# A change to a kernel

A Trainium2 kernel in raw Bass. Each change is traced through the code before it is run; then its result is given, and at the end why.

## The inputs

From the reference program:

~~~python
kernel_name = 'mk_gnn_preln_d2_gnn_r8_310ea3'
~~~

The reference program's inputs, by name, type and shape:

~~~text
x: float32 [6250, 64]
src: int32 [206250]
dst: int32 [206250]
L0_gnn_W1: float32 [64, 128]
L0_gnn_b1: float32 [128]
L0_gnn_W2: float32 [128, 128]
L0_gnn_b2: float32 [128]
L0_gnn_W3: float32 [128, 128]
L0_gnn_b3: float32 [128]
L0_gnn_W4: float32 [128, 64]
L0_gnn_b4: float32 [64]
L1_gnn_WM1: float32 [64, 128]
L1_gnn_bM1: float32 [128]
L1_gnn_WM2: float32 [128, 128]
L1_gnn_bM2: float32 [128]
L1_gnn_WM3: float32 [128, 64]
L1_gnn_bM3: float32 [64]
L1_gnn_WU1: float32 [128, 128]
L1_gnn_bU1: float32 [128]
L1_gnn_WU2: float32 [128, 128]
L1_gnn_bU2: float32 [128]
L1_gnn_WU3: float32 [128, 64]
L1_gnn_bU3: float32 [64]
~~~

## The kernel

This version passes the check below. Parts that the changes do not touch are left out, as marked.

~~~python
import numpy as np
import concourse.bass as bass
from concourse import mybir
from contextlib import ExitStack
FP32 = mybir.dt.float32
BF16 = mybir.dt.bfloat16
I32 = mybir.dt.int32
I16 = mybir.dt.int16
FP32R = mybir.dt.float32r
FP16 = mybir.dt.float16
U16 = mybir.dt.uint16
U8 = mybir.dt.uint8
# ... lines 13 to 16 left out
P = 128
N = 6250
E = 206250
F = 64
H = 128
NW = -(-N // P)
NCH = -(-E // P)
EP = (NCH + 1) * P
NPIV = -(-NCH // P)
FAR = 64 * P
RUN = 64
# ... lines 28 to 34 stand in the diff
GROUP = 32
GROUPS = P // GROUP
HOT_RING = 5
CNT_RING = 3
# ... lines 39 to 43 left out
STEP = 4
SPANS = [(0, 2), (2, 6)] + [(w, min(w + 2 * STEP, NW)) for w in range(6, NW, 2 * STEP)]
PIECE = 7
# ... lines 47 to 53 stand in the diff
    def sb(self, name, shape, dt=FP32):
        return self.ctx.enter_context(self.nc.sbuf_tensor(f"{self.tag}_{name}", shape, dt))
    def ps(self, name, shape, dt=FP32):
        return self.ctx.enter_context(self.nc.psum_tensor(f"{self.tag}_{name}", shape, dt))
    def sem(self, name):
        return self.sems.enter_context(self.nc.semaphore(f"{self.tag}_{name}"))
# ... lines 60 to 64 left out
    return max(g for g, first in enumerate(FIRST_PAIR) if first <= u)
# ... lines 66 to 80 left out
def build(nc, sems, dram, a, xres, sums, keys, seen_sums, ident, load_rest):
    with Phase(nc, "build", sems) as ph:
        sb = ph.sb
# ... lines 84 to 90 stand in the diff
        node = sb("node", [P, NW])
        node_half = sb("node_half", [P, NW])
        grid_lo = sb("grid_lo", [P, P], BF16)
        grid_a = sb("grid_a", [P, NA], BF16)
        ones = sb("ones", [P, P])
# ... lines 96 to 98 left out
        small_b = sb("small_b", [P, P], BF16)
# ... lines 100 to 110 left out
        rows = sb("rows", [P, NW, P], I16)
# ... lines 112 to 127 left out
        ps_out = [ph.ps(f"ps_out{i}", [P, 2, 256]) for i in range(2)]
# ... lines 129 to 167 left out
        with nc.Block() as block:
            @block.sync
            def _(sp):
# ... lines 171 to 179 left out
                for i in range(A_RING):
                    sp.wait_ge(stored[i], 16 * PIECES * len(range(i, NU, A_RING)))
            @block.gpsimd
            def _(pool):
# ... lines 184 to 186 left out
                nc.gpsimd.memset(ones[:, :], 1.0).then_inc(consts, 1)
# ... lines 188 to 190 left out
                nc.gpsimd.iota(grid_lo[:, :], [[1, P]], 0, 0, **kw).then_inc(consts, 1)
                nc.gpsimd.iota(grid_a[:, :], [[1, NA]], 0, 0, **kw).then_inc(consts, 1)
# ... lines 193 to 199 stand in the diff
                                                     bass.IndirectOffsetOnAxis(ap=row_i[:, w:w + 1], axis=0)
                                                     ).then_inc(rows_early if early else rows_in[g], 16)
                def gather_edges(g, lo, hi):
                    pool.wait_ge(starts_known, g + 1)
                    for w in range(lo, hi):
                        nc.gpsimd.indirect_dma_start(edges[:, w, :, :].rearrange("p e k -> p (e k)"), None, a["edges"],
                                                     bass.IndirectOffsetOnAxis(ap=start_i[:, w:w + 1], axis=0)
                                                     ).then_inc(edges_in[g], 16)
# ... lines 208 to 217 stand in the diff
                gather_rows(2, half, SPANS[2][1])
                gather_edges(2, *SPANS[2])
                for t in range(base(NU)):
                    for g in range(2, len(SPANS)):
                        lo, hi = SPANS[g]
# ... lines 223 to 232 left out
            def _(dve):
                v = nc.vector
                done = [0]
                def link(ins):
                    done[0] += 1
                    ins.then_inc(links, 1)
                    dve.wait_ge(links, done[0])
# ... lines 240 to 279 left out
                def match(hot, grid, k, width, u, c, n):
                    shape = [P, n, width // 2, 2]
# ... lines 282 to 350 left out
                for u in range(1, NU):
                    if u > 1:
                        chunk_hots(u, 0, P)
                    for q in range(GROUPS):
# ... lines 355 to 359 left out
                        for g in range(2, len(SPANS)):
                            if (u, q) == (FIRST_PAIR[g] - 1, 0):
                                find_keys(g)
                            if g >= 3 and (u, q) == (FIRST_PAIR[g] - 3, 0):
                                find_starts(g)
# ... lines 365 to 371 stand in the diff
                    act.wait_ge(counted, b + 1)
                    if u >= KEY_RING:
                        act.wait_ge(hot_ready, GROUPS * (u - KEY_RING + 1))
                    nc.scalar.activation(keys_t[:, u % KEY_RING, :, :, :], ps_key[b % CNT_RING][:, :, :, None].broadcast_to([P, 2, P, 2]),
                                         ACT.Identity).then_inc(keys_copied, 1)
                def copy_counts(u, k):
                    b = base(u) + k
                    if k == 0 and u >= A_RING:
                        act.wait_ge(stored[u % A_RING], 16 * PIECES * (u // A_RING))
# ... lines 381 to 442 left out
            def _(pe):
                def turn_keys(u, bank):
                    pe.wait_ge(keyed, group_of(u) + 1)
                    for k in range(2):
                        last = nc.tensor.transpose(ps_key[bank][:, k, :], keys[:, k, 2 * u:2 * u + 2, :].rearrange("p w e -> p (w e)"),
                                                   ident_b[:, :])
                    return last
                def count(u, k):
# ... lines 451 to 458 left out
                    for odd in range(2):
                        kind = (BF16, FP16)[odd]
                        for j, c in enumerate(d[odd::2]):
# ... lines 462 to 464 left out
                            for t in range(both(u)):
                                e = slice(t * RUN, (t + 1) * RUN)
                                last = nc.tensor.matmul(ps_cnt[b % CNT_RING][:, t, j * NW:(j + 1) * NW],
                                                        hot_lo[s % HOT_RING][e, c % GROUP, :].bitcast(kind),
                                                        hot_a[u % 2][e, c, 0:NW].bitcast(kind),
                                                        start=(c == d[0]), stop=(c == d[-1]))
                    last.then_inc(counted, 1)
# ... lines 472 to 478 stand in the diff
                                pe.wait_ge(part2, PIECES)
                                pe.wait_ge(tags, 5)
                            if u >= 2:
# ... lines 482 to 490 stand in the diff
                pe.wait_ge(piv_hot, 1)
                for j in range(NPIV):
                    last = nc.tensor.matmul(ps_hist, piv_lo[:, j, :], piv_hi[:, j, :], start=(j == 0), stop=(j == NPIV - 1))
                last.then_inc(hist_out, 1)
                pe.wait_ge(hist_ready, 1)
                nc.tensor.matmul(ps_row, tri[:, :], hist[:, :], start=True, stop=False)
                nc.tensor.matmul(ps_row, ones[:, :], hist_sum[:, :], start=False, stop=True).then_inc(ranked, 1)
                pe.wait_ge(consts, 9)
                turn_keys(0, 2).then_inc(first_turned, 1)
                def take_off(q, w, parts, last):
# ... lines 501 to 503 left out
                    ins.then_inc(last, 1)
# ... lines 505 to 514 left out
                for q, w in enumerate(sevenths):
# ... lines 516 to 518 left out
                    pe.wait_ge(part1, min(PIECES, q + PIECES - 1))
# ... lines 520 to 529 left out
                use(NU - 1, 0, both(NU - 1) * (NW + 1))
def counts_of(pattern):
    table, seen = [], {}
    for engine in pattern:
        seen[engine] = seen.get(engine, 0) + 1
        table.append((engine, seen[engine]))
    return table
RAW_RING = 4
WIDE_RING = 3
AHEAD = 2
EXPAND = counts_of([("dve", "act")[(e % PIECES) % 2] if e else "pool" for e in range(2 * BLOCKS * PIECES)])
def windows(b):
    return slice(4 * b, min(4 * b + 4, NW))
def columns(b):
    return slice(4 * b * P, min(4 * b + 4, NW) * P)
def net(nc, sems, dram, xres, sums, hT, keys, seen_sums, ident, W, Bc, left, out):
# ... lines 546 to 552 stand in the diff
        xT = sb("xT", [P, 512])
        h1_parts = sb("h1_parts", [P, 512], FP32R)
        wm_high = sb("wm_high", [P, H], I32)
        wm = [sb(f"wm{i}", [P, H], FP32R) for i in range(2)]
        hid = [sb(f"hid{i}", [P, 512]) for i in range(3)]
        high = sb("high", [P, 4, H], I32)
        mid = sb("mid", [P, 4, F])
        h1 = sb("h1", [P, 4, F])
        squares = sb("squares", [P, 4, F])
# ... lines 562 to 567 stand in the diff
        tally = sb("tally", [P, 4, NW])
        totals = sb("totals", [P, 2])
# ... lines 570 to 586 stand in the diff
            ph.sem("norm_" + n) for n in ("sum", "mean", "centre", "square", "sqsum", "root", "inverse", "done"))
        h1_high, h1_split, wm_ready = (ph.sem("p1_" + n) for n in ("h1_high", "h1_split", "wm_ready"))
        turned1, h1_copied, product_m1, relu_m1, product_m2, relu_m2, out_m3, y_ready, y_high, y_split = (
            ph.sem("p1_" + n) for n in ("turned", "h1_copied", "product_m1", "relu_m1", "product_m2", "relu_m2", "out_m3",
                                        "y_ready", "y_high", "y_split"))
# ... lines 592 to 598 stand in the diff
        checks = ph.sem("check_steps")
# ... lines 600 to 602 left out
        check_out = ph.sem("check_out")
        def pieces(number):
            return range(number * BLOCKS * PIECES, (number + 1) * BLOCKS * PIECES)
        chain = pieces(1)[1:PIECES]
# ... lines 607 to 612 stand in the diff
                eng.wait_ge(used, e - WIDE_RING + 1)
            n = nb(e)
            return issue(expanded[e % WIDE_RING][:, 0:n, :, :].rearrange("p w a d -> p (w a d)"),
                         raw[e % RAW_RING][:, 0:n, :, :].rearrange("p w a d -> p (w a d)"))
        def store(sp, b):
            w = windows(b)
            sp.wait_ge(r_ready, b + 1)
            sp.dma_start(out[:, w.start * F:w.stop * F].rearrange("p (w f) -> p w f", f=F), xres[:, w, :]).then_inc(stored, 16)
        with nc.Block() as block:
            @block.sync
            def _(sp):
                for e in range(2 * BLOCKS * PIECES):
                    if e >= RAW_RING:
                        engine, n = EXPAND[e - RAW_RING]
                        sp.wait_ge(grown[engine], n)
# ... lines 628 to 636 left out
                sp.wait_ge(stored, 16 * BLOCKS)
            @block.gpsimd
            def _(pool):
                nc.gpsimd.memset(ones[:, :], 1.0).then_inc(check_consts, 1)
                nc.gpsimd.iota(node[:, :], [[P, NW]], TAG, 1, allow_small_or_imprecise_dtypes=True).then_inc(check_consts, 1)
                done = [0]
                def link(ins):
# ... lines 644 to 651 stand in the diff
                    link(nc.gpsimd.tensor_scalar(source, keys[:, 1, w, :], 0.0, None, ALU.is_ge))
                    link(nc.gpsimd.tensor_tensor(inside, source, inside, ALU.mult))
                    link(nc.gpsimd.tensor_scalar(source, keys[:, 1, w, :], float(P), None, ALU.mult))
                    link(nc.gpsimd.tensor_tensor(source, source, keys[:, 0, w, :], ALU.add))
                    link(nc.gpsimd.tensor_tensor(source, source, inside, ALU.mult))
                    for half in (32, 16, 8, 4, 2):
                        link(nc.gpsimd.tensor_tensor(tagged[:, :, :, 0:half], tagged[:, :, :, 0:half], tagged[:, :, :, half:2 * half],
# ... lines 659 to 664 stand in the diff
                def grow(e):
                    expand(dve, v.tensor_copy, e).then_inc(grown["dve"], 1)
                v.memset(eps[:, :], 1e-5).then_inc(eps_set, 1)
                def split_weights():
                    twice = W["L1_gnn_WM1_twice"]
                    v.tensor_scalar(wm_high[:, :], twice[:, :].bitcast(I32), -4096, None, ALU.bitwise_and).then_inc(wm_ready, 1)
# ... lines 671 to 698 stand in the diff
                        n = w.stop - w.start
                        wide = [P, n, F]
                        def st(k):
                            return stats[:, k, 0:n, None].broadcast_to(wide)
                        if i == 0:
                            dve.wait_ge(used, PIECES * (b + 1))
                            if b:
# ... lines 706 to 714 stand in the diff
                                dve.wait_ge(y_split, b)
                            v.tensor_tensor(mid[:, 0:n, :], ps_f[:, 0:n, :], Bc["L0_gnn_b4"][:, None, :].broadcast_to(wide),
                                            ALU.add).then_inc(x1_half, 1)
                            dve.wait_ge(x1_half, b + 1)
                            v.tensor_tensor(xres[:, w, :], xres[:, w, :], mid[:, 0:n, :], ALU.add).then_inc(x1_ready, 1)
                            dve.wait_ge(x1_ready, b + 1)
                            v.tensor_reduce(stats[:, 0, 0:n], xres[:, w, :], AX.X, ALU.add).then_inc(n_sum, 1)
                            dve.wait_ge(n_sum, b + 1)
                            v.tensor_scalar(stats[:, 1, 0:n], stats[:, 0, 0:n], 1.0 / F, None, ALU.mult).then_inc(n_mean, 1)
# ... lines 724 to 726 left out
                            v.tensor_tensor(h1[:, 0:n, :], xres[:, w, :], st(1), ALU.subtract).then_inc(n_centre, 1)
                        if i == 2:
                            dve.wait_ge(n_square, b + 1)
                            v.tensor_reduce(stats[:, 2, 0:n], squares[:, 0:n, :], AX.X, ALU.add).then_inc(n_sqsum, 1)
# ... lines 731 to 783 left out
                def compare():
                    dve.wait_ge(tallied, PIECES)
                    dve.wait_ge(check_consts, 2)
                    v.scalar_tensor_tensor(tally[:, 2, :], tally[:, 0, :], float(TAG), tally[:, 1, :], ALU.mult, ALU.add).then_inc(checks, 1)
                    dve.wait_ge(checks, 1)
                    v.tensor_tensor(tally[:, 3, :], tally[:, 2, :], node[:, :], ALU.add).then_inc(checks, 1)
                    v.tensor_reduce(totals[:, 0:1], tally[:, 0, :], AX.X, ALU.add).then_inc(checks, 1)
                    dve.wait_ge(checks, 3)
                    v.tensor_tensor(tally[:, 2, :], tally[:, 3, :], seen_sums[:, :, 0], ALU.not_equal).then_inc(checks, 1)
                    dve.wait_ge(checks, 4)
                    v.tensor_reduce(totals[:, 1:2], tally[:, 2, :], AX.X, ALU.add).then_inc(checked, 1)
                def flag_rest():
                    dve.wait_ge(check_out, 1)
                    v.tensor_scalar(wrong[:, :], ps_check[0:1, 0:1], float(E), None, ALU.not_equal).then_inc(checks, 1)
                    dve.wait_ge(checks, 5)
                    v.scalar_tensor_tensor(left[:, :], ps_check[0:1, 1:2], 0.0, wrong[:, :], ALU.is_gt, ALU.max).then_inc(checks, 1)
                    dve.wait_ge(checks, 6)
                for e in [*pieces(0), *pieces(1)]:
                    if e + AHEAD < pieces(1).stop and EXPAND[e + AHEAD][0] == "dve" and e not in chain:
                        grow(e + AHEAD)
                    if e == 3:
                        split_weights()
                    if e == 2 * PIECES + 6:
                        compare()
                    if e == 4 * PIECES:
                        flag_rest()
                    b, i = e // PIECES - 1, e % PIECES
                    if b < BLOCKS:
                        stage1(b, i)
                    else:
                        stage2(b - BLOCKS, i)
                    if e == pieces(1)[PIECES - 1]:
# ... lines 816 to 821 left out
            def _(act):
                def grow(e):
                    expand(act, lambda to, x: nc.scalar.activation(to, x, ACT.Identity), e).then_inc(grown["act"], 1)
# ... lines 825 to 846 stand in the diff
                    w = windows(b)
                    n = w.stop - w.start
                    if i == 0:
                        act.wait_ge(product3, b + 1)
                        relu(hid[0][:, 0:n * P], ps_m[:, 0:n * P], "L0_gnn_b3", relu3)
# ... lines 852 to 874 left out
                for e in [*pieces(0), *pieces(1)]:
# ... lines 876 to 882 left out
                    if e in chain and EXPAND[e + AHEAD][0] == "act":
                        grow(e + AHEAD)
                for i in range(PIECES):
                    stage2(BLOCKS - 1, i)
            @block.tensor
# ... lines 888 to 931 stand in the diff
                    for k in range(PIECE):
                        c = i * PIECE + k
                        for ps, lo in ((ps_hi, 0), (ps_lo, H)):
                            last = nc.tensor.matmul(ps[(b + 1) % 2][:, 0:n * P], first[:, c, lo:lo + H],
                                                    expanded[e % WIDE_RING][:, 0:n, k, :], start=(c == 0), stop=(c == NW - 1))
                    last.then_inc(used, 1)
                def use2(e):
                    b, i = (e // PIECES) % BLOCKS, e % PIECES
                    engine, count = EXPAND[e]
                    pe.wait_ge(grown[engine], count)
                    if i == 0 and b < 2:
                        pe.wait_ge(x_ready, BLOCKS - 1 + b)
                    if i == 0 and b >= 2:
                        pe.wait_ge(z_ready, b - 1)
                    if b == 0:
                        pe.wait_ge(y_split, BLOCKS if i == PIECES - 1 else BLOCKS - 2)
                    n = nb(e)
                    for k in range(PIECE):
                        c = i * PIECE + k
                        last = nc.tensor.matmul(ps_hi[b % 2][:, 0:n * P], second[:, c, :], expanded[e % WIDE_RING][:, 0:n, k, :],
                                                start=(c == 0), stop=(c == NW - 1))
                    last.then_inc(used, 1)
                def stage1(b, i):
                    if 0 <= b < BLOCKS:
                        w = windows(b)
                        n = w.stop - w.start
                        if i == 0:
                            pe.wait_ge(x_ready, b + 1)
                            if b:
                                pe.wait_ge(relu_m2, b)
                            mm(ps_m[:, 0:n * P], W["L0_gnn_W3"][:, :], xT[:, 0:n * P]).then_inc(product3, 1)
                        if i == 1:
                            pe.wait_ge(relu3, b + 1)
                            if b:
                                pe.wait_ge(y_ready, b)
                            for j in range(n):
                                last = mm(ps_f[:, j, :], hid[0][:, j * P:(j + 1) * P], W["L0_gnn_W4"][:, :])
# ... lines 969 to 975 stand in the diff
                            pe.wait_ge(n_done, b + 1)
                            if b:
                                pe.wait_ge(h1_copied, b)
                            for j in range(n):
                                last = nc.tensor.transpose(ps_t[0:F, j * P:(j + 1) * P], h1[:, j, :], ident[:, :])
                            last.then_inc(turned1, 1)
                        if i == 5:
                            pe.wait_ge(h1_split, b + 1)
                            for k in range(2):
                                last = nc.tensor.matmul(ps_m[:, 0:n * P], wm[k][:, :], h1_parts[:, 0:n * P], start=(k == 0), stop=(k == 1))
                            last.then_inc(product_m1, 1)
                        if i == 6:
                            pe.wait_ge(relu_m1, b + 1)
                            mm(ps_m[:, 0:n * P], W["L1_gnn_WM2"][:, :], hid[1][:, 0:n * P]).then_inc(product_m2, 1)
                    if i == 0 and 0 <= b - 1 < BLOCKS:
# ... lines 991 to 995 left out
                        for j in range(n):
                            last = mm(ps_f[:, j, :], hid[2][:, j * P:(j + 1) * P], W["L1_gnn_WM3"][:, :])
                        last.then_inc(out_m3, 1)
                def stage2(b, i):
# ... lines 1000 to 1011 left out
                    if i == 6:
# ... lines 1013 to 1015 left out
                        for j in range(n):
                            last = mm(ps_f[:, j, :], hid[1][:, j * P:(j + 1) * P], W["L1_gnn_WU3"][:, :])
# ... lines 1018 to 1032 left out
def general(nc, sems, a, ident, W, Bc, left, out):
    with Phase(nc, "any", sems) as ph:
        sb = ph.sb
# ... lines 1036 to 1039 left out
        parts64 = parts[:, :, :, :].rearrange("p w t f -> p (w t f)")[:, 0:NW * 3 * F].rearrange(
# ... lines 1041 to 1054 left out
        xT = sb("xT", [P, P])
        hid = [sb(f"hid{i}", [P, P]) for i in range(2)]
        ps_message = ph.ps("ps_message", [P, 3 * H])
        ps_out = [ph.ps(f"ps_out{i}", [P, 3 * H]) for i in range(2)]
        ps_t = ph.ps("ps_t", [P, P])
# ... lines 1060 to 1067 left out
        mlp_ready, turned, xt_ready, product, relued, last_out, finished = (
            ph.sem("mlp_" + n) for n in ("ready", "turned", "xt_ready", "product", "relued", "last_out", "finished"))
        h64, z64 = feat[:, :, 0:F], feat[:, :, F:H]
        sums = [(parts64, F, h64, True), (parts[:, :, :, :], H, feat[:, :, :], True), (parts64, F, z64, False)]
# ... lines 1072 to 1081 left out
        with nc.Block() as block:
# ... lines 1083 to 1107 left out
                def link(ins):
                    done[0] += 1
                    ins.then_inc(links, 1)
                    dve.wait_ge(links, done[0])
# ... lines 1112 to 1165 left out
                            link(v.tensor_tensor(rest[:, w, :], ps_f[:, 0:wide], Bc["L0_gnn_b2r"][:, :], ALU.add))
# ... lines 1167 to 1219 left out
            def _(pe):
                def add_columns(k):
                    p, width, acc, with_self = sums[k]
                    with pe.Fori(0, NCH) as i:
                        pe.wait_ge(hot_ready, i * 2 + (2 * k * NCH + 2))
                        for c in range(NW):
                            last = nc.tensor.matmul(parted(ps_message[:, 0:3 * width], width), src_hot[:, c, :], p[:, c, :, :],
# ... lines 1227 to 1233 left out
                def network(k):
                    h, width, hidden, last, wide = nets[k]
# ... lines 1236 to 1255 left out
_INS = ["x", "src", "dst",
# ... lines 1257 to 1259 left out
def gnn(nc, a, out):
    with ExitStack() as ctx:
        def sb(name, shape, dt=FP32):
            return ctx.enter_context(nc.sbuf_tensor(name, shape, dt))
        dram = {"counts": nc.dram_tensor("edge_counts", [PIECES, P, NW, PIECE * P], U8).ap()}
        left = sb("left", [1, 1], I32)
        ident = sb("identity", [P, P])
        xres = sb("xres", [P, NW, F])
        hT = sb("hT", [P, NW * P])
        sums = hT[:, NW * (P - FX):NW * P].rearrange("p (w f) -> p w f", f=FX)
        keys = sb("keys", [P, 2, 2 * NU, RUN], BF16)
# ... lines 1271 to 1288 stand in the diff
            def _(pool):
                kw = dict(allow_small_or_imprecise_dtypes=True)
# ... lines 1291 to 1293 left out
            def _(dve):
                dve.wait_ge(idx, 2)
                nc.vector.tensor_scalar(ident[:, :], ramp[:, :], lane[:, 0:1], None, ALU.is_equal).then_inc(idx, 1)
                dve.wait_ge(idx, 3)
        def load_rest(sp):
            def row(name):
                w = a[name].shape[0]
# ... lines 1301 to 1310 stand in the diff
                    sp.dma_start(Bc[name][:, :], a[name].rearrange("(f o) -> f o", o=1)).then_inc(loaded, 16)
            sp.dma_start(Bc["L0_gnn_b2r"][:, :], row("L0_gnn_b2")).then_inc(loaded, 16)
            sp.wait_ge(loaded, 16 * loads)
        build(nc, ctx, dram, a, xres, sums, keys, seen_sums, ident, load_rest)
        net(nc, ctx, dram, xres, sums, hT, keys, seen_sums, ident, W, Bc, left, out)
# ... lines 1316 to 1337 left out
~~~

## The check

Each version is built for the chip and then run in the instruction-level simulator with its race detector on. The run must end, and the outputs must be finite and agree with the reference within bounds. A version can fail by a data race, a semaphore race, a deadlock, NaN or inf, wrong values, a read of memory that it has not written, or a refusal by the build. The simulator fills memory that was never written with NaN and refuses most reads of bytes that still belong to an earlier tile. The race detector takes semaphore waits and drains, with what follows from them, as order. Queue order serves between TensorE's matmuls and transposes, except in the row-tile case below; on another engine it does not order a compute instruction's write after an earlier compute instruction's read, whatever the distance. It also counts as data races, when nothing orders them, two engines on one PSUM bank and 32-partition quadrant, reads included; two matmuls from different row tiles of one tiling mode into one bank and quadrant; and two Pool instructions in which different Q7 cores both read or both write the same 16 partitions, the cores being counted from each operand's start partition. A wait on an engine's compute instruction covers its earlier compute instructions. Most reads of SBUF or PSUM bytes last written under another tensor's name are refused, padding included.

## Change 1, to the kernel above

~~~diff
--- before.py
+++ after.py
@@ -28,7 +28,8 @@
 NU = -(-NW // 2)
 NA = NW + NW % 2
 FX = F + 1
-FXP = 196
+FT = F + 2
+FXP = 3 * FT
 TAG = 8192
 SMALLEST = 2.0 ** -9
 FP16_OF_BF16_ONE = 1.875
@@ -47,7 +48,7 @@
 PIECES = NW // PIECE
 BLOCKS = -(-NW // 4)
 FIRST_PAIR = [lo // 2 for lo, hi in SPANS]
-assert NW <= 49 and 2 * P * NU < FAR and NW % PIECE == 0
+assert 4 * 512 <= NW * (P - FX) and NW <= 49 and 2 * P * NU < FAR and NW % PIECE == 0
 class Phase:
     def __init__(self, nc, tag, sems):
         self.nc, self.tag, self.ctx, self.sems = nc, tag, ExitStack(), sems
@@ -84,7 +85,8 @@
         h64 = sums[:, :, 0:F]
         xin = xres[:, :, :]
         parts_pad = sb("parts_pad", [P, NW, FXP], BF16)
-        parts64 = parts_pad[:, :, 0:3 * FX].rearrange("p w (t f) -> p w t f", f=FX)
+        parts66 = parts_pad[:, :, :].rearrange("p w (t f) -> p w t f", f=FT)
+        parts64 = parts66[:, :, :, 1:F + 1]
         ramp = sb("ramp", [P, P])
         part = sb("part", [P, 1])
         node64 = sb("node64", [P, NW])
@@ -193,7 +195,7 @@
                 nc.gpsimd.memset(keys[:, :, NW:2 * NU, :], -1.0).then_inc(consts, 1)
                 nc.gpsimd.iota(tag_parts[:, 0, :], [[0, NW]], 0, 1, **kw).then_inc(tags, 1)
                 nc.gpsimd.iota(tag_parts[:, 1, :], [[P, NW]], TAG, 0, **kw).then_inc(tags, 1)
-                nc.gpsimd.memset(parts64[:, :, 2, F:FX], 0.0).then_inc(tags, 1)
+                nc.gpsimd.memset(parts66[:, :, 2, 0:FT:F + 1], 0.0).then_inc(tags, 1)
                 def gather_rows(g, lo, hi, early=False):
                     for w in range(lo, hi):
                         nc.gpsimd.indirect_dma_start(rows[:, w, :], None, a["dst_rows"],
@@ -208,10 +210,11 @@
                 pool.wait_ge(rows_known, 1)
                 gather_rows(0, *SPANS[0])
                 gather_rows(1, *SPANS[1])
+                gather_edges(0, *SPANS[0])
                 pool.wait_ge(tags, 3)
                 for t in range(2):
-                    nc.gpsimd.tensor_scalar(parts64[:, :, t, F], tag_parts[:, t, :], 1 / SMALLEST, None, ALU.mult).then_inc(tags, 1)
-                gather_edges(0, *SPANS[0])
+                    nc.gpsimd.tensor_scalar(parts66[:, :, t, 0:FT:F + 1], tag_parts[:, t, :, None].broadcast_to([P, NW, 2]), 1 / SMALLEST,
+                                            None, ALU.mult).then_inc(tags, 1)
                 half = SPANS[2][0] + STEP
                 gather_rows(2, SPANS[2][0], half, early=True)
                 gather_edges(1, *SPANS[1])
@@ -365,7 +368,8 @@
                 for u in range(NU - 3, NU):
                     total_pair(u)
                 dve.wait_ge(totalled, NU)
-                link(v.tensor_copy(seen_sums[:, :, :], sums[:, :, F:FX]))
+                v.tensor_copy(seen_sums[:, 0:NW:2, :], sums[:, 0:NW:2, 0:1])
+                link(v.tensor_copy(seen_sums[:, 1:NW:2, :], sums[:, 1:NW:2, F:FX]))
             @block.scalar
             def _(act):
                 def copy_keys(u, b):
@@ -472,7 +476,8 @@
                 def use(u, lo, hi):
                     for t in range(lo, hi):
                         w, c = 2 * u + t // (NW + 1), t % (NW + 1)
-                        to = ps_out[u % 2][:, w % 2, 0:3 * FX]
+                        to = ps_out[u % 2][:, w % 2, 0:3 * FX].rearrange("p (t f) -> p t f", f=FX)
+                        with_check = slice(w % 2, w % 2 + FX)
                         if t == 0:
                             pe.wait_ge(copied, base(u + 1))
                             if u == 0:
@@ -482,9 +487,9 @@
                                 pe.wait_ge(totalled, u - 1)
                         if c < NW:
                             last = nc.tensor.matmul(to, cnts[u % A_RING][:, w % 2, c, :],
-                                                    parts_pad[:, c, 0:3 * FX], start=(c == 0), stop=False)
+                                                    parts66[:, c, :, with_check], start=(c == 0), stop=False)
                         else:
-                            last = nc.tensor.matmul(to, small_b[:, :], parts_pad[:, w, 0:3 * FX],
+                            last = nc.tensor.matmul(to, small_b[:, :], parts66[:, w, :, with_check],
                                                     start=False, stop=True)
                         if c == NW:
                             last.then_inc(summed_out, 1)
@@ -546,7 +551,7 @@
     with Phase(nc, "net", sems) as ph:
         sb = ph.sb
         first = sb("first", [P, NW, 2 * H], FP32R)
-        h0 = sums[:, :, 0:F]
+        flat_sums = sums.rearrange("p w f -> p (w f)")
         second = sb("second", [P, NW, 2 * F], FP32R)
         raw = [sb(f"raw{i}", [P, 4, PIECE, P], U8) for i in range(RAW_RING)]
         expanded = [sb(f"wide{i}", [P, 4, PIECE, P], FP32R) for i in range(WIDE_RING)]
@@ -562,6 +567,8 @@
         stats = sb("stats", [P, 5, 4])
         eps = sb("eps", [P, 1])
         high_f = high[:, :, :].bitcast(FP32)
+        biased = [hT[:, i * 512:(i + 1) * 512].rearrange("p (w f) -> p w f", f=H) for i in range(2)]
+        cut = [hT[:, (2 + i) * 512:(3 + i) * 512].rearrange("p (w f) -> p w f", f=H) for i in range(2)]
         ones = sb("ones", [P, P])
         node = sb("node", [P, NW])
         tagged = sb("tagged", [P, 2, PIECE, RUN])
@@ -570,17 +577,20 @@
         wrong = sb("wrong", [1, 1])
         ps_hi = [ph.ps(f"ps_hi{i}", [P, 512]) for i in range(2)]
         ps_lo = [ph.ps(f"ps_lo{i}", [P, 512]) for i in range(2)]
-        ps_m = ph.ps("ps_m", [P, 512])
-        ps_t = ph.ps("ps_t", [P, 512])
+        ps_mt = ph.ps("ps_mt", [P, 2, 512])
+        ps_m, ps_t = ps_mt[:, 0, :], ps_mt[:, 1, :]
         ps_ft = ph.ps("ps_ft", [P, 512])
+        ps_check = ph.ps("ps_check", [P, 512])
         ps_f = ps_ft[:, 0:4 * F].rearrange("p (w f) -> p w f", f=F)
-        ps_in = (ps_t, ps_ft)
-        ps_check = ph.ps("ps_check", [P, 2])
+        ps_mid = (ps_hi[0], ps_lo[0])
+        ps_in = (ps_ft, ps_check)
         raw_in = [ph.sem(f"raw_in{i}") for i in range(RAW_RING)]
         grown = {e: ph.sem(f"grown_by_{e}") for e in ("act", "dve", "pool")}
         used = ph.sem("piece_used")
-        turned, xt_ready, product_a, relu_a, product_b, relu_b, back_out, split_done = (
-            ph.sem("mlp0_" + n) for n in ("turned", "xt_ready", "product_a", "relu_a", "product_b", "relu_b", "back_out", "split_done"))
+        turned, xt_ready, product_a, relu_a, product_b, biased_ready, cut_ready, high_done, split_done = (
+            ph.sem("mlp0_" + n) for n in ("turned", "xt_ready", "product_a", "relu_a", "product_b", "biased", "cut", "high_done",
+                                          "split_done"))
+        own_added = ph.sem("p1_own_added")
         x_half, x_ready, product3, relu3, out4, x1_half, x1_ready = (
             ph.sem("p1_" + n) for n in ("x_half", "x_ready", "product3", "relu3", "out4", "x1_half", "x1_ready"))
         n_sum, n_mean, n_centre, n_square, n_sqsum, n_root, n_inv, n_done = (
@@ -592,7 +602,6 @@
         z_half, z_ready, product_u1, relu_u1, product_u2, relu_u2, out_u3, r_half, r_ready = (
             ph.sem("p2_" + n) for n in ("z_half", "z_ready", "product_u1", "relu_u1", "product_u2", "relu_u2", "out_u3",
                                         "r_half", "r_ready"))
-        high_ready = ph.sem("high_ready")
         eps_set = ph.sem("eps_set")
         stored = ph.sem("result_stored")
         check_consts = ph.sem("check_constants")
@@ -607,6 +616,20 @@
         def nb(e):
             b = (e // PIECES) % BLOCKS
             return min(4, NW - 4 * b)
+        def halves(b):
+            n = windows(b).stop - windows(b).start
+            return n - n // 2, n // 2
+        def features_of(w, rows):
+            return flat_sums[:, w * FX + 1:w * FX + 1 + rows]
+        def half(b):
+            return slice(2 * P * (b % 2), 2 * P * (b % 2 + 1))
+        def slot(b, j):
+            at = (j % 2) * halves(b)[0] + j // 2
+            return slice(at * P, (at + 1) * P)
+        def own_tiles(e):
+            b, i = e // PIECES, e % PIECES
+            return [(j, (4 * b + j) % PIECE) for j in range(nb(e)) if (4 * b + j) // PIECE == i]
+        own_pieces = [e for e in pieces(0) if own_tiles(e)]
         def expand(eng, issue, e):
             eng.wait_ge(raw_in[e % RAW_RING], 16 * (e // RAW_RING + 1))
             if e >= WIDE_RING:
@@ -644,8 +667,17 @@
                     done[0] += 1
                     ins.then_inc(pool_steps, 1)
                     pool.wait_ge(pool_steps, done[0])
-                expand(pool, nc.gpsimd.tensor_copy, 0).then_inc(grown["pool"], 1)
-                for i in range(PIECES):
+                def add_own(b):
+                    for e in pieces(0)[b * PIECES:(b + 1) * PIECES]:
+                        if e not in own_pieces:
+                            continue
+                        engine, count = EXPAND[e]
+                        pool.wait_ge(grown[engine], count)
+                        for j, k in own_tiles(e):
+                            tile = expanded[e % WIDE_RING][:, j, k, :]
+                            last = nc.gpsimd.tensor_tensor(tile, tile, ident[:, :], ALU.add)
+                        last.then_inc(own_added, 1)
+                def tally_keys(i):
                     w = slice(i * PIECE, (i + 1) * PIECE)
                     inside, source = tagged[:, 0, :, :], tagged[:, 1, :, :]
                     nc.gpsimd.tensor_scalar(inside, keys[:, 1, w, :], float(NW), None, ALU.is_lt)
@@ -659,6 +691,16 @@
                                                      ALU.add))
                     nc.gpsimd.tensor_tensor(tally[:, 0:2, w], tagged[:, :, :, 0], tagged[:, :, :, 1], ALU.add).then_inc(tallied, 1)
                     pool.wait_ge(tallied, i + 1)
+                expand(pool, nc.gpsimd.tensor_copy, 0).then_inc(grown["pool"], 1)
+                for i in range(PIECES + 1):
+                    if i >= 4:
+                        add_own(i - 3)
+                    elif i == 0:
+                        add_own(0)
+                    if i < PIECES:
+                        tally_keys(i)
+                for b in range(5, BLOCKS):
+                    add_own(b)
             @block.vector
             def _(dve):
                 v = nc.vector
@@ -671,28 +713,29 @@
                     dve.wait_ge(wm_ready, 1)
                     v.tensor_copy(wm[0][:, :], wm_high[:, :].bitcast(FP32)).then_inc(wm_ready, 1)
                     v.tensor_tensor(wm[1][:, :], twice[:, :], wm_high[:, :].bitcast(FP32), ALU.subtract).then_inc(wm_ready, 1)
-                def copy0(b):
-                    n = (windows(b).stop - windows(b).start) * P
-                    dve.wait_ge(turned, b + 1)
-                    if b:
-                        dve.wait_ge(product_a, b)
-                    v.tensor_copy(xT[0:F, 0:n], ps_in[b % 2][0:F, 0:n]).then_inc(xt_ready, 1)
+                def bias0(b):
+                    n = windows(b).stop - windows(b).start
+                    dve.wait_ge(product_b, b + 1)
+                    if b >= 2:
+                        dve.wait_ge(split_done, b - 1)
+                    v.tensor_tensor(biased[b % 2][:, 0:n, :], ps_mid[b % 2][:, 0:n * P].rearrange("p (w f) -> p w f", f=H),
+                                    Bc["L0_gnn_b2r"][:, None, :].broadcast_to([P, n, H]), ALU.add).then_inc(biased_ready, 1)
+                    dve.wait_ge(biased_ready, b + 1)
+                    if b >= 2:
+                        dve.wait_ge(high_done, b - 1)
+                    v.tensor_scalar(cut[b % 2][:, 0:n, :].bitcast(I32), biased[b % 2][:, 0:n, :].bitcast(I32), -4096, None,
+                                    ALU.bitwise_and).then_inc(cut_ready, 1)
                 def split0(b):
                     w = windows(b)
                     n = w.stop - w.start
-                    ps = ps_lo[b % 2][:, 0:n * P].rearrange("p (w f) -> p w f", f=P)
-                    dve.wait_ge(back_out, b + 1)
-                    if b:
-                        dve.wait_ge(split_done, b)
-                    v.tensor_scalar(high[:, 0:n, :], ps.bitcast(I32), -4096, None, ALU.bitwise_and).then_inc(high_ready, 1)
-                    dve.wait_ge(high_ready, b + 1)
-                    v.tensor_copy(first[:, w, 0:H], high_f[:, 0:n, :])
-                    v.tensor_tensor(first[:, w, H:2 * H], ps, high_f[:, 0:n, :], ALU.subtract).then_inc(split_done, 1)
-                for s in range(BLOCKS + 3):
+                    dve.wait_ge(high_done, b + 1)
+                    v.scalar_tensor_tensor(first[:, w, H:2 * H], biased[b % 2][:, 0:n, :], 0.0, first[:, w, 0:H].bitcast(FP32),
+                                           ALU.max, ALU.subtract).then_inc(split_done, 1)
+                for s in range(BLOCKS + 1):
                     if s < BLOCKS:
-                        copy0(s)
-                    if 0 <= s - 3:
-                        split0(s - 3)
+                        bias0(s)
+                    if s:
+                        split0(s - 1)
                 def stage1(b, i):
                     if 0 <= b < BLOCKS:
                         w = windows(b)
@@ -706,9 +749,9 @@
                                 dve.wait_ge(product3, b)
                             else:
                                 dve.wait_ge(product_a, BLOCKS)
-                            v.tensor_tensor(xT[:, 0:n * P], ps_hi[(b + 1) % 2][:, 0:n * P], hT[:, columns(b)], ALU.add).then_inc(x_half, 1)
+                            v.tensor_copy(xT[:, 0:n * P], ps_lo[(b + 1) % 2][:, 0:n * P]).then_inc(x_half, 1)
                             dve.wait_ge(x_half, b + 1)
-                            v.tensor_tensor(xT[:, 0:n * P], xT[:, 0:n * P], ps_lo[(b + 1) % 2][:, 0:n * P], ALU.add).then_inc(x_ready, 1)
+                            v.tensor_tensor(xT[:, 0:n * P], xT[:, 0:n * P], ps_hi[(b + 1) % 2][:, 0:n * P], ALU.add).then_inc(x_ready, 1)
                         if i == 1:
                             dve.wait_ge(out4, b + 1)
                             if b:
@@ -825,22 +868,38 @@
                 def relu(to, ps, name, done):
                     nc.scalar.activation(to, ps, ACT.Relu, bias=Bc[name][:, 0:1]).then_inc(done, 1)
                 act.wait_ge(eps_set, 1)
+                def copy0(b):
+                    at = slice(half(b).start, half(b).start + halves(b)[0] * P)
+                    rows = P if halves(b)[1] else F
+                    act.wait_ge(turned, b + 1)
+                    if b >= 2:
+                        act.wait_ge(product_a, b - 1)
+                    nc.scalar.activation(xT[0:rows, at], ps_in[b % 2][0:rows, 0:halves(b)[0] * P], ACT.Identity).then_inc(xt_ready, 1)
+                def relu0(b):
+                    first_n, second_n = halves(b)
+                    act.wait_ge(product_a, b + 1)
+                    if b >= 2:
+                        act.wait_ge(product_b, b - 1)
+                    banks = 2 if second_n else 1
+                    n = first_n * P
+                    relu(hid[b % 2][:, 0:banks * n].rearrange("p (t n) -> p t n", t=banks),
+                         ps_mt[:, 0:banks, 0:n], "L0_gnn_b1", relu_a)
+                def high0(b):
+                    w = windows(b)
+                    act.wait_ge(cut_ready, b + 1)
+                    nc.scalar.activation(first[:, w, 0:H], cut[b % 2][:, 0:w.stop - w.start, :], ACT.Relu).then_inc(high_done, 1)
+                copy0(0)
+                copy0(1)
                 for s in range(BLOCKS + 2):
-                    b = s - 1
-                    if 0 <= b < BLOCKS:
-                        n = (windows(b).stop - windows(b).start) * P
-                        act.wait_ge(product_a, b + 1)
-                        if b >= 2:
-                            act.wait_ge(product_b, b - 1)
-                        relu(hid[b % 2][:, 0:n], ps_m[:, 0:n], "L0_gnn_b1", relu_a)
-                    b = s - 2
-                    if 0 <= b < BLOCKS:
-                        n = (windows(b).stop - windows(b).start) * P
-                        act.wait_ge(product_b, b + 1)
-                        relu(hT[:, columns(b)], ps_hi[b % 2][:, 0:n], "L0_gnn_b2", relu_b)
-                for e in pieces(0)[0:AHEAD]:
-                    if EXPAND[e][0] == "act":
-                        grow(e)
+                    if s < BLOCKS:
+                        relu0(s)
+                    if s == BLOCKS + 1:
+                        grow(1)
+                    if 0 <= s - 2:
+                        high0(s - 2)
+                    if s + 2 < BLOCKS:
+                        copy0(s + 2)
+                assert [e for e in pieces(0)[0:AHEAD] if EXPAND[e][0] == "act"] == [1]
                 def stage1(b, i):
                     if not 0 <= b < BLOCKS:
                         return
@@ -888,44 +947,51 @@
             def _(pe):
                 def mm(*args, **kw):
                     return nc.tensor.matmul(*args, start=True, stop=True)
-                for s in range(BLOCKS + 3):
-                    b = s
+                def turn0(b):
+                    n = windows(b).stop - windows(b).start
+                    if b >= 2:
+                        pe.wait_ge(xt_ready, b - 1)
+                    for j in range(0, n, 2):
+                        rows, at = min(2, n - j) * F, j // 2 * P
+                        last = nc.tensor.transpose(ps_in[b % 2][0:rows, at:at + P], features_of(4 * b + j, rows), ident[:, :])
+                    last.then_inc(turned, 1)
+                def layer0(b):
+                    at = half(b).start
+                    pe.wait_ge(xt_ready, b + 1)
+                    if b:
+                        pe.wait_ge(relu_a, b)
+                    for t, n in enumerate(halves(b)):
+                        if n:
+                            e = slice(t * F, (t + 1) * F)
+                            last = mm(ps_mt[:, t, 0:n * P], W["L0_gnn_W1_twice"][e, :], xT[e, at:at + n * P])
+                    last.then_inc(product_a, 1)
+                def nodes0(b):
+                    pe.wait_ge(relu_a, b + 1)
+                    if b >= 2:
+                        pe.wait_ge(biased_ready, b - 1)
+                    for j in range(windows(b).stop - windows(b).start):
+                        last = mm(ps_mid[b % 2][:, j * P:(j + 1) * P], hid[b % 2][:, slot(b, j)], W["L0_gnn_W2"][:, :])
+                    last.then_inc(product_b, 1)
+                turn0(0)
+                turn0(1)
+                for b in range(BLOCKS + 1):
                     if b < BLOCKS:
-                        if b >= 2:
-                            pe.wait_ge(xt_ready, b - 1)
-                        for j, w in enumerate(range(windows(b).start, windows(b).stop)):
-                            last = nc.tensor.transpose(ps_in[b % 2][0:F, j * P:(j + 1) * P], h0[:, w, :], ident[:, :])
-                        last.then_inc(turned, 1)
-                    b = s - 1
-                    if 0 <= b < BLOCKS:
-                        n = (windows(b).stop - windows(b).start) * P
-                        pe.wait_ge(xt_ready, b + 1)
-                        if b:
-                            pe.wait_ge(relu_a, b)
-                        mm(ps_m[:, 0:n], W["L0_gnn_W1"][:, :], xT[0:F, 0:n]).then_inc(product_a, 1)
-                    b = s - 2
-                    if 0 <= b < BLOCKS:
-                        n = (windows(b).stop - windows(b).start) * P
-                        pe.wait_ge(relu_a, b + 1)
-                        if b >= 2:
-                            pe.wait_ge(relu_b, b - 1)
-                        mm(ps_hi[b % 2][:, 0:n], W["L0_gnn_W2"][:, :], hid[b % 2][:, 0:n]).then_inc(product_b, 1)
-                    b = s - 3
-                    if 0 <= b < BLOCKS:
-                        pe.wait_ge(relu_b, b + 1)
-                        if b >= 2:
-                            pe.wait_ge(split_done, b - 1)
-                        for j, w in enumerate(range(windows(b).start, windows(b).stop)):
-                            last = nc.tensor.transpose(ps_lo[b % 2][:, j * P:(j + 1) * P], hT[:, w * P:(w + 1) * P], ident[:, :])
-                        last.then_inc(back_out, 1)
+                        layer0(b)
+                    if b:
+                        nodes0(b - 1)
+                    if b + 2 < BLOCKS:
+                        turn0(b + 2)
                 def use1(e):
                     b, i = (e // PIECES) % BLOCKS, e % PIECES
                     engine, count = EXPAND[e]
-                    pe.wait_ge(grown[engine], count)
+                    if e in own_pieces:
+                        pe.wait_ge(own_added, own_pieces.index(e) + 1)
+                    else:
+                        pe.wait_ge(grown[engine], count)
                     if b == 0:
-                        pe.wait_ge(split_done, max(BLOCKS - 1, -(-(i + 1) * PIECE // 4)))
+                        pe.wait_ge(split_done, -(-(i + 1) * PIECE // 4))
                     if i == 0 and b == 1:
-                        pe.wait_ge(relu_b, BLOCKS)
+                        pe.wait_ge(biased_ready, BLOCKS)
                     if i == 0 and b >= 2:
                         pe.wait_ge(x_ready, b - 1)
                     n = nb(e)
@@ -969,7 +1035,7 @@
                             last.then_inc(out4, 1)
                             if b == 2:
                                 pe.wait_ge(checked, 1)
-                                mm(ps_check[:, :], ones[:, :], totals[:, :]).then_inc(check_out, 1)
+                                mm(ps_check[:, 0:2], ones[:, :], totals[:, :]).then_inc(check_out, 1)
                         if i == 4:
                             if b == 0:
                                 pe.wait_ge(wm_ready, 3)
@@ -1271,18 +1337,21 @@
         seen_sums = sb("seen_sums", [P, NW, 1])
         W, Bc = {}, {}
         ROWS = ("L0_gnn_b4", "L1_gnn_bM3", "L1_gnn_bU3")
+        TWICE = ("L0_gnn_W1", "L1_gnn_WM1")
         for name in _INS[3:]:
             if a[name].shape.__len__() == 2:
-                W[name] = sb("w_" + name, list(a[name].shape))
-                if name == "L1_gnn_WM1":
-                    W["L1_gnn_WM1_twice"] = sb("w_twice", [P, H])
+                if name in TWICE:
+                    W[name + "_twice"] = sb("w_twice_" + name, [P, H])
+                    W[name] = W[name + "_twice"][0:F, :]
+                else:
+                    W[name] = sb("w_" + name, list(a[name].shape))
             elif name in ROWS:
                 Bc[name] = sb("b_" + name, [P, a[name].shape[0]])
             else:
                 Bc[name] = sb("b_" + name, [a[name].shape[0], 1])
         Bc["L0_gnn_b2r"] = sb("b_L0_gnn_b2r", [P, H])
         loaded = ctx.enter_context(nc.semaphore("weights_loaded"))
-        loads = len(_INS) - 3 + 1 + 2
+        loads = len(_INS) - 3 + 1 + len(TWICE)
         idx = ctx.enter_context(nc.semaphore("index_ready"))
         with nc.sbuf_tensor("eye_ramp", [P, P], FP32) as ramp, nc.sbuf_tensor("eye_lane", [P, 1], FP32) as lane, nc.Block() as block:
             @block.gpsimd
@@ -1301,10 +1370,11 @@
                 return a[name].rearrange("(o f) -> o f", o=1).broadcast_to([P, w])
             for name in _INS[3:]:
                 if name in W:
-                    sp.dma_start(W[name][:, :], a[name]).then_inc(loaded, 16)
-                    if name == "L1_gnn_WM1":
+                    if name in TWICE:
                         for half in range(2):
-                            sp.dma_start(W["L1_gnn_WM1_twice"][half * F:(half + 1) * F, :], a[name]).then_inc(loaded, 16)
+                            sp.dma_start(W[name + "_twice"][half * F:(half + 1) * F, :], a[name]).then_inc(loaded, 16)
+                    else:
+                        sp.dma_start(W[name][:, :], a[name]).then_inc(loaded, 16)
                 elif name in ROWS:
                     sp.dma_start(Bc[name][:, :], row(name)).then_inc(loaded, 16)
                 else:
~~~

### Trace

Step 1, inventory in diff order.
- Constants: FT = 66, FXP = 198, with NW = 49, NU = 25, PIECES = 7, BLOCKS = 13. A new assert.
- `parts66` is a view of `parts_pad`; `parts64` becomes columns 1 to 64.
- Pool: the memset and tag writes go to columns 0 and 65; `gather_edges(0)` moves ahead of `tags` 4 and 5.
- DVE: `seen_sums` is filled in even and odd halves.
- PE `use`: the moving operand is `parts66[:, c, :, with_check]`.
- Net: `flat_sums`, `biased` and `cut` in hT; PSUM `ps_mt`, `ps_check`, `ps_mid`, `ps_in`; new semaphores `biased_ready`, `cut_ready`, `high_done`, `own_added`; helpers.
- Pool: `add_own` is interleaved with `tally_keys`.
- DVE: `bias0`, `split0`; the stage1 sum drops hT.
- ACT: `copy0`, `relu0`, `high0`, `grow(1)`.
- PE: `turn0`, `layer0`, `nodes0`, waits in `use1`; `ps_check[:, 0:2]`.
- Weights: a doubled W1, loads count.

Step 2, sums layout. An even w uses slice(0, 65), so check first, then features; an odd w uses slice(1, 66), so features, then check. `features_of(w, 128)` starts at w*65+1; window w's features end at w*65+64 and those of w+1 start at w*65+65, so the pair is contiguous. For w = 48 and rows = 64 the end is 3120+1+64 = 3185 = 49*65, in bounds. `seen_sums` takes column 0 for even and 64 for odd windows. The columns match.

Step 3, tags. `0:FT:F + 1` gives columns 0 and 65. Features occupy 1 to 64, so bytes are disjoint. PE holds `pe.wait_ge(tags, 5)` before the first use. Could the moved gather block tags? It waits for `starts_known` 1; the producer's body is left out, but nothing printed makes it depend on `use`. No fault is visible.

Step 4, space. `assert 4 * 512 <= NW * (P - FX)` is 2048 <= 3087. `biased` and `cut` fill hT columns 0 to 2047 and sums starts at 3087, so no overlap. PSUM: ps_hi 2, ps_lo 2, ps_mt 2, ps_ft 1, ps_check 1, in total 8 banks, which is the number the Trainium skill's PSUM page gives. `parts_pad` grows by 49*2*2 = 196 bytes.

Step 5, the first network. PE: turn0(0), turn0(1), then layer0(b), nodes0(b-1), turn0(b+2). ACT: copy0(0), copy0(1), then relu0(s), high0(s-2), copy0(s+2). DVE: bias0(s), split0(s-1).
- b = 0: turned 1, xt_ready 1, product_a 1, relu_a 1, then nodes0(0) gives product_b 1, and bias0(0) gives biased_ready 1 and cut_ready 1.
- DVE's split0(0) needs high_done 1, which is ACT s = 2, after relu0(2), which needs product_a 3 and product_b 1. PE's layer0(2) needs xt_ready 3 (copy0(2), at ACT s = 0) and relu_a 2. Before it, nodes0(1) comes at PE b = 2 after layer0(2). No cycle.
- Middle, b = 6: nodes0(6) waits for biased_ready 5, meaning bias0(4) has read `ps_mid[0]`. bias0(6) waits for split_done 5, so `biased[0]` is free, and high_done 5, so `cut[0]` is free.
- Last, b = 12: halves (1, 0), rows = F, one bank in `relu0`. ACT s = 14 runs grow(1) and high0(12).
The two layer0 matmuls run on different row tiles, but write banks 0 and 1 of `ps_mt`, so they do not share a bank.

Step 6, hand-over to stage 1. use1 with b = 0 writes ps_hi[1] and ps_lo[1]; `ps_mid` is ps_hi[0] and ps_lo[0]. With i = 0 it waits for split_done 2, covering windows 0 to 7. b = 1 writes the index-0 banks after `pe.wait_ge(biased_ready, BLOCKS)`. Both are closed.

Step 7, split values. `cut` keeps the high 20 bits, `high0` applies Relu, and the low part is max(biased, 0) minus that. A negative gives 0 and 0. The own term now enters through ident added to the tile with c = 4b+j, k = (4b+j) % 7. The algebra holds.

Step 8, Pool's new order. The loop `for i in range(PIECES + 1)` runs:
- i = 0: add_own(0), tally 0; i = 1, 2, 3: tallies 1, 2, 3.
- i = 4: add_own(1), tally 4; i = 5: add_own(2), tally 5.
- i = 6: add_own(3), then tally 6; i = 7: add_own(4), then 5 to 12.
Each tally increments `tallied` by one, as `pool.wait_ge(tallied, i + 1)` confirms, so `tallied` is 6 until add_own(3) has been passed.

Step 9, what add_own(3) waits for. b = 3 has windows 12, 13 (piece 1) and 14, 15 (piece 2), so e = 22 and e = 23. EXPAND picks ("dve", "act")[(e % 7) % 2]: 22 % 7 = 1 is act; 23 % 7 = 2 is dve. DVE's pieces up to 23 are 2, 4, 6, 7, 9, 11, 13, 14, 16, 18, 20, 21, 23, so the wait is `grown["dve"]` >= 13.

Step 10, is DVE able to supply the 13th? Its loop runs `grow(e + AHEAD)` at e with AHEAD = 2. Piece 21 (the 12th) is grown at e = 19; at e = 20, EXPAND[22] is act, so nothing is grown; piece 23 is grown at e = 21. But at e = 20 stands `if e == 2 * PIECES + 6: compare()`, beginning with `dve.wait_ge(tallied, PIECES)`, that is 7. Could another line grow 23 sooner? `chain` holds only pieces 92 to 97, and the prologue pieces 0 and 1 belong to pool and act. Some DVE lines are left out, but the printed call in the loop is the one for piece 23.
So DVE waits at e = 20 for tally 6, Pool waits ahead of tally 6 for piece 23, and piece 23 stands behind DVE's wait. This is a cycle, independent of timing. Before the change the tally loop waited on no grown piece beyond Pool's own.

Step 11, earlier own pieces. e = 0 (pool), e = 7 (dve, grown at loop e = 5), e = 8 (act) and e = 15 (act) all precede DVE's e = 20, so the run reaches the cycle. ACT grows 15 and 22 on its own queue.

Step 12, remaining places. The loads count: two doubled names take four DMAs, plus b2r, so len(_INS) - 3 + 1 + 2 agrees. `ps_check[:, 0:2]` is read by flag_rest after check_out. Pool's `tensor_tensor` mixes FP32R and FP32, SBUF only; the Trainium skill does not say that this is refused.

Step 13, weighing. The cycle of steps 8 to 10 is certain on every schedule. The only competitor is a build refusal over operand types, for which no line speaks. The forecast is a deadlock between DVE's compare and Pool's add_own(3).

Verdict before the run: it deadlocks (chance of passing: 3 in 100).

### Result

The version deadlocked.

~~~text
DeadlockException: Deadlock detected!
simulate(): machine quiescent with 18 timeline(s) still parked — deadlock:
  core 0 I-11083: parked on SemWait { wait: SyncWait { sync_type: semaphore, id: 160, ant_name: Some("net_grown_by_dve"), wait_mode: sem_ge_imm, wait_value: Some(13), wait_reg: None }, receive_overhead_ns: 0 }
  core 0 I-11583: parked on SemWait { wait: SyncWait { sync_type: semaphore, id: 160, ant_name: Some("net_grown_by_dve"), wait_mode: sem_ge_imm, wait_value: Some(13), wait_reg: None }, receive_overhead_ns: 35 }
  core 0 I-11865: parked on SemWait { wait: SyncWait { sync_type: semaphore, id: 215, ant_name: Some("net_keys_tallied"), wait_mode: sem_ge_imm, wait_value: Some(7), wait_reg: None }, receive_overhead_ns: 11 }
[cut]
~~~

## Trying a fix

Steps 8 to 10 found this: `net_grown_by_dve` at 13 is Pool's wait in `add_own(3)`, and `net_keys_tallied` at 7 is DVE's in `compare()`. With DVE's order left as it is, the last tally must precede that wait; putting `tally_keys(i)` first in each turn keeps the interleaving. The message is cut.

~~~diff
--- before.py
+++ after.py
@@ -694,10 +694,10 @@
                 expand(pool, nc.gpsimd.tensor_copy, 0).then_inc(grown["pool"], 1)
                 for i in range(PIECES + 1):
+                    if i < PIECES:
+                        tally_keys(i)
                     if i >= 4:
                         add_own(i - 3)
                     elif i == 0:
                         add_own(0)
-                    if i < PIECES:
-                        tally_keys(i)
                 for b in range(5, BLOCKS):
                     add_own(b)
~~~

Tally 6 now follows only `add_own(2)`, whose piece 15 ACT grows at e = 13, ahead of DVE's `compare()` at e = 20. DVE then reaches e = 21 and grows piece 23, so `add_own(3)` ends. Every `own_added` count keeps its order, and no space is added. The risk left is a race or value fault further on that the deadlock hid, perhaps in left-out lines; the printed handovers look closed. Chance of passing: 86 in 100.

The patched version passed the check.

The pass confirms that `tally_keys(6)` ahead of `add_own(3)` breaks the cycle; the patched version was not run on a chip. It is a cure that swaps two calls and keeps the interleaving, but `add_own(0)` now follows tally 0. "Tally 6 now follows only `add_own(2)`" is false: `add_own(0)` and `add_own(1)` precede it too. That ACT grows piece 15 "at e = 13" guesses at left-out ACT lines.

## Why change 1 failed

The deciding rule comes from the code: each engine's stream stops at an unmet wait, so an increment placed behind that wait cannot release it. Before the change, Pool's tallies stood behind no piece grown by DVE, which protected `compare()`. A chip would hang too; the Trainium skill's page "Debugging Trainium Hangs" lists unsatisfiable semaphore waits as a cause.

The trace in hindsight. The forecast was right. Step 10 decided it, with steps 8 and 9 supplying the two sides.

Step 5 has a false wording: "Before it, nodes0(1) comes at PE b = 2". `nodes0(1)` follows `layer0(2)`; the last `nodes0` call before `layer0(2)` is `nodes0(0)`, at b = 1. The conclusion of no cycle there stands.

Step 3 rested on a left-out producer of `starts_known`, step 10 partly on left-out DVE lines, and step 11 on left-out ACT lines. The failing run settles step 10's doubt. The patched version keeps the mixed FP32R and FP32 `tensor_tensor` that step 12 left open, so this check accepts it.

To carry over. When an in-order engine gains waits on pieces that another engine grows, placed ahead of an increment that the other engine awaits, compute which piece each new wait needs. Then compare the loop trip that issues that piece with the trip at which the other engine blocks.
